# A change to a kernel

A Trainium2 kernel in raw Bass. Each change is traced through the code before it is run; then its result is given, and at the end why.

## The inputs

From the reference program:

~~~python
kernel_name = 'mk_adaln_d1_jaxref_r4_b88a9c'
~~~

The reference program's inputs, by name, type and shape:

~~~text
L0_attn_x: float32 [8, 512, 256]
L0_attn_in_proj_w: float32 [1024, 256]
L0_attn_conv_w: float32 [512, 4]
L0_attn_conv_b: float32 [512]
L0_attn_x_proj_w: float32 [48, 512]
L0_attn_dt_proj_w: float32 [512, 16]
L0_attn_dt_proj_b: float32 [512]
L0_attn_A_log: float32 [512, 16]
L0_attn_D: float32 [512]
L0_attn_out_proj_w: float32 [256, 512]
L0_attn_ln1_w: float32 [256]
L0_attn_ln1_b: float32 [256]
L0_attn_ffn_w1: float32 [512, 256]
L0_attn_ffn_b1: float32 [512]
L0_attn_ffn_w2: float32 [256, 512]
L0_attn_ffn_b2: float32 [256]
L0_attn_ln2_w: float32 [256]
L0_attn_ln2_b: float32 [256]
L0_ffn_gate_w: float32 [256, 8]
L0_ffn_gate_b: float32 [8]
L0_ffn_w1: float32 [8, 256, 1024]
L0_ffn_b1: float32 [8, 1024]
L0_ffn_w2: float32 [8, 1024, 256]
L0_ffn_b2: float32 [8, 256]
L0_c: float32 [8, 256]
L0_wmod: float32 [256, 1536]
~~~

## The kernel

This version passes the check below. Parts that the changes do not touch are left out, as marked.

~~~python
import concourse.bass as bass
from concourse import mybir
from contextlib import ExitStack
B, L, DM = 8, 512, 256
DI, DS, DC, DTR = 512, 16, 4, 16
NE, FF = 8, 1024
P = 128
TT = L // P
FT = DM // P
JT = DI // P
UNITS = JT * DS
SLOT = 2
# ... lines 13 to 16 left out
NSS = 3
ROWS = 256
CAP = B * L + ROWS
NTILE = (2 * B * L + NE * (ROWS - 1)) // ROWS
IDLE_ROW = NE * CAP
# ... lines 22 to 27 stand in the diff
ALU = mybir.AluOpType
ACT = mybir.ActivationFunctionType
AX = mybir.AxisListType
def wait(engine, sem, value):
    if isinstance(value, int) and value <= 0:
        return
    engine.wait_ge(sem, value)
def wait_apart(engine, sem, value, long_done):
    if not isinstance(value, int):
        value = engine.to_reg(value)
    engine.wait_ge(long_done, 1)
    wait(engine, sem, value)
class Ordered:
    def __init__(self, engine, sem, n):
        self.engine, self.sem, self.n, self.at = engine, sem, n, 0
    def done(self, ins):
        self.at += 1
        ins.then_inc(self.sem, 1)
    def settle(self, seq):
        wait(self.engine, self.sem, seq * self.n + self.at)
    def settle_apart(self, seq, long_done):
        wait_apart(self.engine, self.sem, seq * self.n + self.at, long_done)
    def finish(self):
        assert self.at == self.n, (self.at, self.n)
        self.at = 0
def scan_program(nc, t, d, out, keep):
    ident, ones, zero_bias, e_iota8, e_base, count = (
        keep[k] for k in ("ident", "ones", "zero_bias", "e_iota8", "e_base", "count"))
    ctx = ExitStack()
    with ctx:
        def sb(name, shape, dt=F32):
            return ctx.enter_context(nc.sbuf_tensor(name, shape, dt))
        def sem(name):
            return ctx.enter_context(nc.semaphore(name))
        w_in = sb("w_in", [P, FT, 2 * DI])
        w_x = sb("w_x", [P, JT, DTR + 2 * DS])
        w_dt = sb("w_dt", [DTR, DI])
# ... lines 65 to 70 left out
        dt_b = sb("dt_b", [P, JT])
# ... lines 72 to 78 left out
        before = sb("before", [P, P])
        token_no = sb("token_no", [P, 2, TT])
        mod_col = sb("mod_col", [P, 4, B])
        mod_now = sb("mod_now", [P, 4])
        xrow = sb("xrow", [P, TT, DM])
        h_t = sb("h_t", [P, FT, L])
        h_res = sb("h_res", [P, FT, L])
# ... lines 86 to 93 stand in the diff
        c_bc = sb("c_bc", [P, DS, L])
        bx = sb("bx", [P, NBX, 2, L])
        hc = sb("hc", [P, NHC, L])
        yg = sb("yg", [P, JT, L])
        norm = sb("norm", [P, TT, DM])
        h2_t = sb("h2_t", [P, FT, L])
        f1 = sb("f1", [P, JT, L])
        mod_row = sb("mod_row", [P, 4, DM])
        x1 = sb("x1", [P, TT, DM])
# ... lines 103 to 105 left out
        lnv = sb("lnv", [P, TT])
        rstd = sb("rstd", [P, TT])
# ... lines 108 to 110 left out
        lnv0 = sb("lnv0", [P, TT])
        rstd0 = sb("rstd0", [P, TT])
        tmp0 = sb("tmp0", [P, TT])
        logits = sb("logits", [P, TT, NE])
        top_v = sb("top_v", [P, TT, 8])
        top_i = sb("top_i", [P, TT, 8], U32)
        top_f = sb("top_f", [P, TT, 8])
# ... lines 118 to 120 left out
        slot_f = sb("slot_f", [P, TT, NE])
        prod = sb("prod", [P, TT, NE])
        slot_s = sb("slot_s", [P, 2, TT])
        slot_i = sb("slot_i", [P, 2, TT], U32)
# ... lines 125 to 136 left out
        ss = [ctx.enter_context(nc.psum_tensor(f"ss{i}", [P, L], F32)) for i in range(NSS)]
        ysum = ctx.enter_context(nc.psum_tensor("ysum", [P, L], F32))
        fp = [ctx.enter_context(nc.psum_tensor(f"fp{i}", [P, L], F32)) for i in range(2)]
        bp = [ctx.enter_context(nc.psum_tensor(f"bp{i}", [P, L], F32)) for i in range(2)]
# ... lines 141 to 149 left out
        consts_set = sem("consts_set")
        pool_set = sem("pool_set")
        cond_silu = sem("cond_silu")
        mod_full = sem("mod_full")
# ... lines 154 to 161 stand in the diff
        xin_full = sem("xin_full")
        tap_last = sem("tap_last")
        conv_done = sem("conv_done")
        xs_ready = sem("xs_ready")
        zin_full = sem("zin_full")
        z_copied = sem("z_copied")
        z_ready = sem("z_ready")
# ... lines 169 to 175 stand in the diff
        u_ready = sem("u_ready")
        exp_done = sem("exp_done")
# ... lines 178 to 180 left out
        y_summed = sem("y_summed")
        y_read = sem("y_read")
# ... lines 183 to 190 stand in the diff
        f1_full = sem("f1_full")
        f1_copied = sem("f1_copied")
        f1_ready = sem("f1_ready")
        f2_full = sem("f2_full")
        n2_ready = sem("n2_ready")
        x1_ready = sem("x1_ready")
        n3_ready = sem("n3_ready")
# ... lines 198 to 203 left out
        slots_ready = sem("slots_ready")
        v_own = sem("v_own")
        vf_own = sem("vf_own")
# ... lines 207 to 233 stand in the diff
                for dst, src in (
                    (w_mod, t["wmod"].rearrange("(k p) n -> p k n", p=P)),
# ... lines 236 to 239 left out
                    (w_x[:, :, :], t["x_proj_t"].rearrange("(k p) n -> p k n", p=P)),
# ... lines 241 to 279 left out
            def load_bc(g):
                def step(s):
                    wait(sp, hc_ready, s * UNITS - (UNITS - (JT - 1) * DS - 4 * (g + 1)))
                    n = slice(4 * g, 4 * g + 4)
                    for dst, at in ((b_bc, 0), (c_bc, DS)):
                        src = d["bc"][at + 4 * g:at + 4 * g + 4, :].unsqueeze(0).to_broadcast([P, 4, L])
                        sp.dma_start(dst[:, n, :], src).then_inc(bc_loaded[g], 16)
                return step
            def load_res(s):
                wait(sp, x1_stored, 16 * s)
                wait(sp, n3_ready, s)
                wait(sp, h3_ready, s)
                sp.dma_start(x1[:, :, :], t["x"][s, :, :].rearrange("(k p) n -> p k n", p=P)).then_inc(res_loaded, 16)
                sp.dma_start(mod_row[:, :, :],
                             d["mod_rows"][bass.ds(s, 1), :, :].to_broadcast([P, 4, DM])).then_inc(res_loaded, 16)
            def store_x1(s):
# ... lines 296 to 304 stand in the diff
            own = Ordered(pool, p_own, 3)
            def prelude():
# ... lines 307 to 309 left out
                nc.gpsimd.iota(pad_no[:, 1:2].bitcast(U32), [[0, 1]], base=B, channel_multiplier=0).then_inc(pp_own, 1)
                pool.wait_ge(pp_own, 2)
# ... lines 312 to 331 stand in the diff
                    pool.wait_ge(z_ready, s + 1)
                    nc.gpsimd.tensor_tensor(yg[:, j, :], yg[:, j, :], zs[:, j, :], ALU.mult).then_inc(y_gated, 1)
# ... lines 334 to 361 stand in the diff
                    pool.wait_ge(u_ready, JT * s + j + 1)
                if j == 0 and st % 4 == 0:
                    pool.wait_ge(bc_loaded[st // 4], 32 * (s + 1))
                back_to = {0: -2, 1: 0, 2: -4}.get(q, 2 * q - 4)
                wait(pool, scan_done, UNITS * s + back_to)
# ... lines 367 to 376 stand in the diff
        def _(act):
            def prelude():
                act.wait_ge(loaded, 16 * NW)
                act.wait_ge(consts_set, 1)
                nc.scalar.activation(cond_t, cond_t, ACT.Silu).then_inc(cond_silu, 1)
                nc.scalar.preload_act_table_set("natural_log_exp_and_others")
                nc.scalar.activation(a_neg[:, :, :], a_neg[:, :, :], ACT.Exp).then_inc(a_ready, 1)
                act.wait_ge(a_ready, 1)
# ... lines 385 to 397 stand in the diff
                wait(act, zin_full, JT * s)
                act.wait_ge(mod_copied, 2 + s + 1)
                for f in range(FT):
                    nc.scalar.activation(h_t[:, f, :], fp[f][:, :], ACT.Identity, scale=mod_now[:, 2 + f:3 + f],
                                         bias=mod_now[:, f:f + 1]).then_inc(h_ready, 1)
            def tap(j):
                def step(s):
                    if j == 0:
                        wait(act, u_ready, JT * (s - 1))
                        wait(act, y_read, JT * (s - 1))
                    wait_apart(act, xin_full, JT * s + j + 1, consts_set)
                    nc.scalar.activation(xs[:, s % 2, j, :], fp[j % 2][:, :], ACT.Identity,
                                         scale=conv_w[:, j, DC - 1:DC], bias=conv_b[:, j:j + 1]).then_inc(tap_last, 1)
                return step
            def silu_x(s):
                wait_apart(act, conv_done, JT * (s + 1), consts_set)
                nc.scalar.activation(xs[:, s % 2, :, :], xs[:, s % 2, :, :], ACT.Silu).then_inc(xs_ready, 1)
                nc.scalar.preload_act_table_set("natural_log_exp_and_others")
# ... lines 416 to 429 stand in the diff
                act.wait_ge(xproj_full, s + 1)
                wait(act, bc_stored, 16 * s)
# ... lines 432 to 449 stand in the diff
                for f in range(FT):
                    nc.scalar.activation(h2_t[:, f, :], bp[f][:, :], ACT.Identity, scale=ln1_w[:, f:f + 1],
                                         bias=ln1_b[:, f:f + 1]).then_inc(h2_ready, 1)
            def copy_f1(j):
                def step(s):
                    act.wait_ge(f1_full, JT * s + j + 1)
                    if j == 0:
                        wait(act, f2_full, s)
                    nc.scalar.activation(f1[:, j, :], bp[j % 2][:, :], ACT.Identity,
                                         bias=f1_b[:, j:j + 1]).then_inc(f1_copied, 1)
                return step
            def copy_h3(s):
                act.wait_ge(h3t_full, s + 1)
                for f in range(FT):
                    nc.scalar.activation(h2_t[:, f, :], bp[f][:, :], ACT.Identity,
                                         bias=zero_bias[:, 0:1]).then_inc(h3t_ready, 1)
            def decay(s, n):
                for k in range(n * SLOT, (n + 1) * SLOT):
                    j, st = divmod(k, DS)
                    if st == 0:
                        act.wait_ge(dt_ready, JT * s + j + 1)
                    before_it = {0: 0, 1: -2, 2: -1}.get(k, k - 2)
                    wait(act, hc_ready, UNITS * s + before_it)
# ... lines 473 to 487 stand in the diff
            def prelude():
                pe.wait_ge(loaded, 16 * NW)
                pe.wait_ge(cond_silu, 1)
                pe.wait_ge(consts_set, 1)
                for k in range(3):
                    for f in range(FT):
                        last = nc.tensor.matmul(ss[k][0:B, :], cond_t[:, f, :], w_mod[:, f, k * L:(k + 1) * L],
# ... lines 495 to 511 left out
            def in_proj(dst, col):
                for f in range(FT):
                    last = nc.tensor.matmul(dst, w_in[:, f, col:col + P], h_t[:, f, :],
                                            start=(f == 0), stop=(f == FT - 1))
                return last
            def x_in(j):
                def step(s):
                    pe.wait_ge(h_ready, FT * (s + 1))
                    if j >= 2:
                        pe.wait_ge(conv_done, JT * s + j - 1)
                    in_proj(fp[j % 2][:, :], j * P).then_inc(xin_full, 1)
# ... lines 523 to 562 stand in the diff
            def ffn1(j):
                def step(s):
                    pe.wait_ge(h2_ready, FT * (s + 1))
                    if j >= 2:
                        pe.wait_ge(f1_copied, JT * s + j - 1)
                    for f in range(FT):
                        last = nc.tensor.matmul(bp[j % 2][:, :], w_f1[:, f, j * P:(j + 1) * P], h2_t[:, f, :],
# ... lines 570 to 578 stand in the diff
                        nc.tensor.matmul(o, f1[:, j, q * P:(q + 1) * P], w_f2[:, j, :], start=False, stop=False)
# ... lines 580 to 586 stand in the diff
            def gate(s):
                pe.wait_ge(h3t_ready, FT * (s + 1))
                for q in range(TT):
                    o = bp[0][:, q * NE:(q + 1) * NE]
                    nc.tensor.matmul(o, ones[0:1, :], gate_b[0:1, :], start=True, stop=False)
                    for f in range(FT):
                        last = nc.tensor.matmul(o, h2_t[:, f, q * P:(q + 1) * P], w_gate[:, f, :],
                                                start=False, stop=(f == FT - 1))
                last.then_inc(logits_full, 1)
            def rank(s):
# ... lines 597 to 600 left out
            def state_sum(s, n):
                for k in range(n * SLOT, (n + 1) * SLOT):
                    j, st = divmod(k, DS)
                    if st == 0:
                        wait(pe, y_read, JT * s + j)
                    pe.wait_ge(hc_ready, UNITS * s + k + 1)
                    nc.tensor.matmul(ysum[:, :], ident[:, :], hc[:, k % NHC, :], start=(st == 0),
                                     stop=(st == DS - 1)).then_inc(y_summed, 1)
            def prelude_all():
# ... lines 610 to 626 stand in the diff
                pre[0] += 1
                ins.then_inc(v0_own, 1)
                dve.wait_ge(v0_own, pre[0])
            def prelude():
                nc.vector.memset(ones[:, :], 1.0)
                nc.vector.memset(zero_bias[:, :], 0.0)
# ... lines 633 to 643 left out
                for k, part in enumerate((2, 5)):
# ... lines 645 to 647 left out
                    link(nc.vector.tensor_scalar(sgn8[:, k, :], g, 0.0, 2.0, ALU.is_ge, ALU.mult))
                    link(nc.vector.scalar_tensor_tensor(mag8[:, k, :], sgn8[:, k, :], -1.0, mag8[:, k, :],
                                                        ALU.add, ALU.mult))
                link(nc.vector.tensor_tensor(row8[:, 0, :], mag8[:, 0, :], ln2w8, ALU.mult))
                link(nc.vector.tensor_tensor(row8[:, 1, :], mag8[:, 0, :], ln2b8, ALU.mult))
# ... lines 653 to 660 stand in the diff
                o.settle_apart(s, consts_set)
                for q in range(TT):
# ... lines 663 to 692 stand in the diff
            def conv(j):
                def step(s):
                    dve.wait_ge(tap_last, JT * s + j + 1)
                    for k in range(1, DC):
                        dst = xs[:, s % 2, j, k:L]
                        ins = nc.vector.scalar_tensor_tensor(dst, fp[j % 2][:, 0:L - k], conv_w[:, j, DC - 1 - k:DC - k],
                                                             dst, ALU.mult, ALU.add)
                        if k < DC - 1:
                            ins.then_inc(tap_own, 1)
                            dve.wait_ge(tap_own, (JT * s + j) * (DC - 2) + k)
# ... lines 703 to 714 stand in the diff
                    dve.wait_ge(y_summed, UNITS * s + (j + 1) * DS)
                    if j == 0:
                        wait(dve, out_full, s)
                    nc.vector.scalar_tensor_tensor(yg[:, j, :], xs[:, s % 2, j, :], d_skip[:, j:j + 1], ysum[:, :],
                                                   ALU.mult, ALU.add).then_inc(y_read, 1)
# ... lines 720 to 789 stand in the diff
                    dve.wait_ge(bx_ready, PAIRS * s + k // 2 + 1)
                bank = ss[k % NSS][:, :]
                nc.vector.tensor_tensor_scan(bank, bank, bx[:, (k // 2) % NBX, k % 2, :], 0.0,
                                             ALU.mult, ALU.add).then_inc(scan_done, 1)
            def times_c(k, s):
                dve.wait_ge(scan_done, UNITS * s + k + 1)
# ... lines 796 to 798 left out
                nc.vector.tensor_tensor(hc[:, k % NHC, :], ss[k % NSS][:, :], c_bc[:, k % DS, :],
                                        ALU.mult).then_inc(hc_ready, 1)
            def scans(s, n):
                if n == 0:
                    recur(0, s)
                for k in range(n * SLOT, (n + 1) * SLOT):
                    if k + 1 < UNITS:
# ... lines 806 to 815 stand in the diff
    RB = ROWS // P
    MT = FF // P
    STEPS = B * L // ROWS
    ctx = ExitStack()
    with ctx:
        def sb(name, shape, dt=F32):
            return ctx.enter_context(nc.sbuf_tensor(name, shape, dt))
        def ps(name):
            return ctx.enter_context(nc.psum_tensor(name, [P, 512], F32))
        def sem(name):
            return ctx.enter_context(nc.semaphore(name))
# ... lines 827 to 849 left out
        gates = [sb(f"gates{i}", [P, RB, DM]) for i in range(2)]
        hidden = [sb(f"hidden{i}", [P, MT, ROWS]) for i in range(2)]
# ... lines 852 to 962 left out
            def relu(j, par, i):
                act.wait_ge(w1_ready, j + 1)
                if not isinstance(j, int) or j > 1:
                    act.wait_ge(down_full, j - 1)
                for c in range(4):
                    act.wait_ge(up_full, 4 * j + c + 1)
                    for m in (2 * c, 2 * c + 1):
                        last = nc.scalar.activation(hidden[par][:, m, :], up[c][:, (m % 2) * ROWS:(m % 2 + 1) * ROWS],
                                                    ACT.Relu, bias=b1[par][:, m:m + 1])
                    last.then_inc(hidden_ready, 1)
# ... lines 973 to 1138 left out
~~~

## The check

Each version is built for the chip and then run in the instruction-level simulator with its race detector on. The run must end, and the outputs must be finite and agree with the reference within bounds. A version can fail by a data race, a semaphore race, a deadlock, NaN or inf, wrong values, a read of memory that it has not written, or a refusal by the build. The simulator fills memory that was never written with NaN and refuses most reads of bytes that still belong to an earlier tile.

## Change 1, to the kernel above

~~~diff
--- before.py
+++ after.py
@@ -22,6 +22,8 @@
 RW = DM + 2
 LN_EPS_OUT, LN_EPS_IN = 1e-5, 1e-12
 SLOPE = 0.01
+ROOT_GUESS = 0x5F3759DF
+NEWTON = 3
 F32 = mybir.dt.float32
 U32 = mybir.dt.uint32
 I32 = mybir.dt.int32
@@ -86,8 +88,7 @@
         xs = sb("xs", [P, 2, JT, L])
         zs = sb("zs", [P, JT, L])
         x_dbl = sb("x_dbl", [DTR + 2 * DS, L])
-        soft = sb("soft", [P, L])
-        relu_dt = sb("relu_dt", [P, L])
+        relu_dt = sb("relu_dt", [P, 2, L])
         dt = sb("dt", [P, JT, L])
         u = sb("u", [P, JT, L])
         b_bc = sb("b_bc", [P, DS, L])
@@ -154,8 +155,6 @@
         mod_copied = sem("mod_copied")
         a_ready = sem("a_ready")
         rows_ready = sem("rows_ready")
-        ln0_var = sem("ln0_var")
-        ln0_log = sem("ln0_log")
         x_normed = sem("x_normed")
         xt_full = sem("xt_full")
         h_ready = sem("h_ready")
@@ -169,7 +168,6 @@
         xproj_full = sem("xproj_full")
         xdbl_ready = sem("xdbl_ready")
         dt_full = sem("dt_full")
-        abs_taken = sem("abs_taken")
         log_ready = sem("log_ready")
         relu_ready = sem("relu_ready")
         dt_ready = sem("dt_ready")
@@ -183,8 +181,6 @@
         y_gated = sem("y_gated")
         out_full = sem("out_full")
         res_copied = sem("res_copied")
-        ln_var = sem("ln_var")
-        ln_log = sem("ln_log")
         n1_ready = sem("n1_ready")
         n1t_full = sem("n1t_full")
         h2_ready = sem("h2_ready")
@@ -207,27 +203,30 @@
         p_own = sem("p_own")
         a_own = sem("a_own")
         v0_own = sem("v0_own")
+        vt_own = sem("vt_own")
         pp_own = sem("pp_own")
         tap_own = sem("tap_own")
         NW = 26
         block = ctx.enter_context(nc.Block())
-        def program(engine, prelude, front, gates, back, scan, last_front=None):
-            def slots(f, g, k, s):
+        def program(engine, prelude, front, gates, back, tail, scan):
+            def slots(f, g, k, s, e):
                 for n in range(NSLOT):
                     if s is not None:
                         scan(s, n)
-                    for table, seq in ((gates, g), (back, k), (front, f)):
+                    for table, seq in ((gates, g), (tail, e), (back, k), (front, f)):
                         if seq is not None:
                             for step in table.get(n, ()):
                                 step(seq)
             prelude()
-            slots(0, None, None, None)
-            slots(1, 0, None, 0)
-            slots(2, 1, 0, 1)
-            with engine.Fori(0, B - 3) as i:
-                slots(i + 3, i + 2, i + 1, i + 2)
-            slots(None, B - 1, B - 2, B - 1)
-            slots(None, None, B - 1, None)
+            slots(0, None, None, None, None)
+            slots(1, 0, None, 0, None)
+            slots(2, 1, 0, 1, None)
+            slots(3, 2, 1, 2, 0)
+            with engine.Fori(0, B - 4) as i:
+                slots(i + 4, i + 3, i + 2, i + 3, i + 1)
+            slots(None, B - 1, B - 2, B - 1, B - 3)
+            slots(None, None, B - 1, None, B - 2)
+            slots(None, None, None, None, B - 1)
         @block.sync
         def _(sp):
             def prelude():
@@ -296,9 +295,9 @@
                 sp.wait_ge(x1_ready, s + 1)
                 sp.dma_start(out[s, :, :].rearrange("(k p) n -> p k n", p=P), x1[:, :, :]).then_inc(x1_stored, 16)
             program(sp, prelude,
-                    front={0: [load_x], 24: [store_bc], 26: [load_bc(0)], 27: [load_bc(1)],
-                           29: [load_bc(2)], 31: [load_bc(3)]},
-                    gates={}, back={2: [load_res], 20: [store_x1]}, scan=lambda s, n: None)
+                    front={0: [load_x], 25: [store_bc], 26: [load_bc(0)], 28: [load_bc(1)],
+                           30: [load_bc(2)], 31: [load_bc(3)]},
+                    gates={}, back={6: [load_res]}, tail={0: [store_x1]}, scan=lambda s, n: None)
             sp.wait_ge(x1_stored, 16 * B)
         @block.gpsimd
         def _(pool):
@@ -312,20 +311,11 @@
                 for k in range(2):
                     last = nc.gpsimd.tensor_copy(pad_rows[:, k, DM:RW].bitcast(U32), pad_no.bitcast(U32))
                 last.then_inc(pool_set, 1)
-            def softplus(j):
-                def step(s):
-                    par = s % 2
-                    pool.wait_ge(log_ready, s * JT + j + 1)
-                    pool.wait_ge(relu_ready, s * JT + j + 1)
-                    wait(pool, exp_done, (s - 1) * UNITS + (j + 1) * DS)
-                    nc.gpsimd.tensor_tensor(dt[:, j, :], relu_dt[:, :], soft[:, :], ALU.add).then_inc(dt_ready, 1)
+            def times_dt(j):
+                def step(s):
                     pool.wait_ge(dt_ready, s * JT + j + 1)
-                    nc.gpsimd.tensor_tensor(u[:, j, :], dt[:, j, :], xs[:, par, j, :], ALU.mult).then_inc(u_ready, 1)
-                return step
-            def copy_res(s):
-                wait(pool, out_full, s)
-                wait_apart(pool, h_ready, FT * (s + 1), pool_set)
-                nc.gpsimd.tensor_copy(h_res[:, :, :], h_t[:, :, :]).then_inc(res_copied, 1)
+                    nc.gpsimd.tensor_tensor(u[:, j, :], dt[:, j, :], xs[:, s % 2, j, :], ALU.mult).then_inc(u_ready, 1)
+                return step
             def gate_y(j):
                 def step(s):
                     pool.wait_ge(y_read, JT * s + j + 1)
@@ -334,28 +324,33 @@
                 return step
             def row(k):
                 return mod_row[:, k, :].unsqueeze(1).to_broadcast([P, TT, DM])
-            def residual(s):
+            def scale_n2(s):
                 pool.wait_ge(n2_ready, s + 1)
                 pool.wait_ge(res_loaded, 32 * (s + 1))
                 own.done(nc.gpsimd.tensor_tensor(norm[:, :, :], norm[:, :, :], row(0), ALU.mult))
+            def shift_n2(s):
                 own.settle(s)
                 own.done(nc.gpsimd.tensor_tensor(norm[:, :, :], norm[:, :, :], row(1), ALU.add))
+            def residual(s):
                 own.settle(s)
                 nc.gpsimd.tensor_tensor(x1[:, :, :], norm[:, :, :], x1[:, :, :], ALU.add).then_inc(x1_ready, 1)
-            def modulate(s):
+            def scale_n3(s):
                 pool.wait_ge(n3_ready, s + 1)
                 own.done(nc.gpsimd.tensor_tensor(norm[:, :, :], norm[:, :, :], row(2), ALU.mult))
+            def shift_n3(s):
                 own.settle(s)
                 wait(pool, scattered, 16 * 2 * TT * s)
                 nc.gpsimd.tensor_tensor(h3[:, :, 0:DM], norm[:, :, :], row(3), ALU.add).then_inc(h3_ready, 1)
                 own.finish()
-            def scatter(s):
-                wait_apart(pool, slots_ready, s + 1, pool_set)
-                for k in range(2):
-                    for q in range(TT):
+            def scatter(q):
+                def step(s):
+                    if q == 0:
+                        wait_apart(pool, slots_ready, s + 1, pool_set)
+                    for k in range(2):
                         nc.gpsimd.indirect_dma_start(
                             d["region"], bass.IndirectOffsetOnAxis(slot_i[:, k, q:q + 1], 0), h3[:, q, :], None,
                         ).then_inc(scattered, 16)
+                return step
             def products(s, n):
                 q, j, st = n, n * SLOT // DS, n * SLOT % DS
                 if q % (DS // 2) == 0:
@@ -367,10 +362,12 @@
                 nc.gpsimd.tensor_tensor(bx[:, q % NBX, :, :], u[:, j, :].unsqueeze(1).to_broadcast([P, 2, L]),
                                         b_bc[:, st:st + 2, :], ALU.mult).then_inc(bx_ready, 1)
             program(pool, prelude,
-                    front={26: [softplus(0)]},
-                    gates={2: [softplus(1)], 4: [softplus(2)], 6: [softplus(3)], 8: [copy_res],
-                           21: [gate_y(0)], 22: [gate_y(1)], 26: [gate_y(2)]},
-                    back={1: [gate_y(3)], 19: [residual], 24: [modulate], 31: [scatter]},
+                    front={29: [times_dt(0)], 30: [times_dt(1)]},
+                    gates={4: [times_dt(2)], 5: [times_dt(3)],
+                           14: [gate_y(0)], 19: [gate_y(1)], 27: [gate_y(2)]},
+                    back={3: [gate_y(3)], 24: [scale_n2], 25: [shift_n2], 26: [residual], 29: [scale_n3],
+                          30: [shift_n3]},
+                    tail={6: [scatter(0)], 7: [scatter(1)], 8: [scatter(2)], 9: [scatter(3)]},
                     scan=products)
             pool.wait_ge(scattered, 16 * 2 * TT * B)
         @block.scalar
@@ -385,13 +382,6 @@
                 nc.scalar.activation(a_neg[:, :, :], a_neg[:, :, :], ACT.Identity, scale=-1.0,
                                      bias=zero_bias[:, 0:1]).then_inc(a_ready, 1)
                 act.wait_ge(a_ready, 2)
-            def guess(sem_in, n_in, k_in, sem_out, lnv_, rstd_):
-                def step(s):
-                    act.wait_ge(sem_in, n_in * s + k_in)
-                    nc.scalar.activation(rstd_, lnv_, ACT.Ln, bias=zero_bias[:, 0:1]).then_inc(sem_out, 1)
-                    act.wait_ge(sem_out, 2 * (n_in * s + k_in) - 1)
-                    nc.scalar.activation(rstd_, rstd_, ACT.Exp, scale=-0.5, bias=zero_bias[:, 0:1]).then_inc(sem_out, 1)
-                return step
             def hidden(s):
                 act.wait_ge(xt_full, s + 1)
                 wait(act, res_copied, s)
@@ -416,14 +406,13 @@
             def silu_z(s):
                 act.wait_ge(z_copied, JT * (s + 1))
                 nc.scalar.activation(zs[:, :, :], zs[:, :, :], ACT.Silu).then_inc(z_ready, 1)
-                if isinstance(s, int) and s == B - 1:
-                    nc.scalar.preload_act_table_set("natural_log_exp_and_others")
+                nc.scalar.preload_act_table_set("natural_log_exp_and_others")
             def copy_z(j):
                 def step(s):
                     act.wait_ge(zin_full, JT * s + j + 1)
                     if j == 0:
                         wait(act, y_gated, JT * s)
-                    nc.scalar.activation(zs[:, j, :], fp[(1, 1, 1, 0)[j]][:, :], ACT.Identity,
+                    nc.scalar.activation(zs[:, j, :], fp[(1, 0, 1, 0)[j]][:, :], ACT.Identity,
                                          bias=zero_bias[:, 0:1]).then_inc(z_copied, 1)
                 return step
             def copy_xdbl(s):
@@ -432,18 +421,24 @@
                 wait(act, dt_full, JT * s)
                 nc.scalar.activation(x_dbl[:, :], fp[0][0:DTR + 2 * DS, :], ACT.Identity,
                                      bias=zero_bias[0:DTR + 2 * DS, 0:1]).then_inc(xdbl_ready, 1)
-            def softlog(j):
+            def softplus(j):
                 def step(s):
                     act.wait_ge(dt_full, JT * s + j + 1)
-                    wait(act, dt_ready, JT * s + j)
-                    nc.scalar.activation(soft[:, :], fp[(1, 0, 0, 0)[j]][:, :], ACT.Abs,
-                                         bias=dt_b[:, j:j + 1]).then_inc(abs_taken, 1)
-                    act.wait_ge(abs_taken, JT * s + j + 1)
-                    nc.scalar.activation(soft[:, :], soft[:, :], ACT.Exp, scale=-1.0,
+                    wait(act, dt_ready, JT * s + j - 1)
+                    bank = fp[(1, 0, 1, 0)[j]][:, :]
+                    nc.scalar.activation(relu_dt[:, j % 2, :], bank, ACT.Relu, bias=dt_b[:, j:j + 1])
+                    wait(act, exp_done, UNITS * (s - 1) + (j + 1) * DS)
+                    nc.scalar.activation(dt[:, j, :], bank, ACT.Abs, bias=dt_b[:, j:j + 1]).then_inc(relu_ready, 1)
+                    act.wait_ge(relu_ready, JT * s + j + 1)
+                    nc.scalar.activation(dt[:, j, :], dt[:, j, :], ACT.Exp, scale=-1.0,
                                          bias=zero_bias[:, 0:1]).then_inc(a_own, 1)
                     act.wait_ge(a_own, JT * s + j + 1)
-                    nc.scalar.activation(soft[:, :], soft[:, :], ACT.Ln, bias=ones[:, 0:1]).then_inc(log_ready, 1)
-                return step
+                    nc.scalar.activation(dt[:, j, :], dt[:, j, :], ACT.Ln, bias=ones[:, 0:1]).then_inc(log_ready, 1)
+                return step
+            def copy_res(s):
+                wait(act, out_full, s)
+                nc.scalar.activation(h_res[:, :, :], h_t[:, :, :], ACT.Identity,
+                                     bias=zero_bias[:, 0:1]).then_inc(res_copied, 1)
             def hidden2(s):
                 act.wait_ge(n1t_full, s + 1)
                 wait(act, logits_full, s)
@@ -473,15 +468,12 @@
                     nc.scalar.activation(ss[k % NSS][:, :], dt[:, j, :], ACT.Exp, scale=a_neg[:, j, st:st + 1],
                                          bias=zero_bias[:, 0:1]).then_inc(exp_done, 1)
             program(act, prelude,
-                    front={8: [guess(ln0_var, 1, 1, ln0_log, lnv0[:, :], rstd0[:, :])],
-                           12: [hidden], 14: [tap(0)], 15: [tap(1)], 17: [tap(2)], 18: [tap(3)],
-                           20: [silu_x], 23: [copy_xdbl], 25: [softlog(0)]},
-                    gates={1: [softlog(1)], 2: [copy_z(0)], 3: [softlog(2)], 4: [copy_z(1)],
-                           5: [softlog(3)], 6: [copy_z(2)], 7: [copy_z(3)], 20: [silu_z]},
-                    back={6: [guess(ln_var, 3, 1, ln_log, lnv[:, :], rstd[:, :])], 9: [hidden2],
-                          11: [copy_f1(0), copy_f1(1)], 12: [copy_f1(2)], 13: [copy_f1(3)],
-                          18: [guess(ln_var, 3, 2, ln_log, lnv[:, :], rstd[:, :])],
-                          22: [guess(ln_var, 3, 3, ln_log, lnv[:, :], rstd[:, :])], 26: [copy_h3]},
+                    front={14: [hidden], 16: [tap(0)], 17: [tap(1)], 19: [tap(2)], 20: [tap(3)],
+                           22: [silu_x], 25: [copy_xdbl], 27: [softplus(0)], 28: [softplus(1)]},
+                    gates={2: [softplus(2)], 3: [softplus(3)], 5: [copy_z(0)], 6: [copy_z(1)],
+                           10: [copy_res], 11: [copy_z(2)], 12: [copy_z(3)], 13: [silu_z]},
+                    back={12: [hidden2], 14: [copy_f1(0)], 15: [copy_f1(1)], 16: [copy_f1(2)], 17: [copy_f1(3)]},
+                    tail={0: [copy_h3]},
                     scan=decay)
         @block.tensor
         def _(pe):
@@ -523,40 +515,45 @@
                 return step
             def z_in(j):
                 def step(s):
-                    if j == 0:
-                        pe.wait_ge(relu_ready, JT * s + 1)
-                    elif j == 3:
-                        pe.wait_ge(relu_ready, JT * s + JT)
+                    if j < 2:
+                        pe.wait_ge(relu_ready, JT * s + j + 3)
                     else:
-                        pe.wait_ge(z_copied, JT * s + j)
-                    in_proj(fp[(1, 1, 1, 0)[j]][:, :], DI + j * P).then_inc(zin_full, 1)
-                return step
-            def x_proj(s):
-                pe.wait_ge(xs_ready, s + 1)
-                for j in range(JT):
-                    last = nc.tensor.matmul(fp[0][0:DTR + 2 * DS, :], w_x[:, j, :], xs[:, s % 2, j, :],
-                                            start=(j == 0), stop=(j == JT - 1))
-                last.then_inc(xproj_full, 1)
+                        pe.wait_ge(z_copied, JT * s + j - 1)
+                    in_proj(fp[(1, 0, 1, 0)[j]][:, :], DI + j * P).then_inc(zin_full, 1)
+                return step
+            def x_proj(half):
+                def step(s):
+                    if half == 0:
+                        pe.wait_ge(xs_ready, s + 1)
+                    for j in (2 * half, 2 * half + 1):
+                        last = nc.tensor.matmul(fp[0][0:DTR + 2 * DS, :], w_x[:, j, :], xs[:, s % 2, j, :],
+                                                start=(j == 0), stop=(j == JT - 1))
+                    if half == 1:
+                        last.then_inc(xproj_full, 1)
+                return step
             def dt_proj(j):
                 def step(s):
                     pe.wait_ge(xdbl_ready, s + 1)
                     if j >= 2:
-                        pe.wait_ge(relu_ready, JT * s + j)
-                    nc.tensor.matmul(fp[(1, 0, 0, 0)[j]][:, :], w_dt[:, j * P:(j + 1) * P], x_dbl[0:DTR, :],
+                        pe.wait_ge(relu_ready, JT * s + j - 1)
+                    nc.tensor.matmul(fp[(1, 0, 1, 0)[j]][:, :], w_dt[:, j * P:(j + 1) * P], x_dbl[0:DTR, :],
                                      start=True, stop=True).then_inc(dt_full, 1)
                 return step
-            def out_proj(s):
-                pe.wait_ge(y_gated, JT * (s + 1))
-                pe.wait_ge(res_copied, s + 1)
-                wait(pe, slots_ready, s)
-                for q in range(TT):
+            def out_proj(q):
+                def step(s):
+                    if q == 0:
+                        pe.wait_ge(y_gated, JT * (s + 1))
+                        pe.wait_ge(res_copied, s + 1)
+                        wait(pe, slots_ready, s)
                     o = bp[q // 2][:, (q % 2) * DM:(q % 2 + 1) * DM]
                     for j in range(JT):
                         nc.tensor.matmul(o, yg[:, j, q * P:(q + 1) * P], w_out[:, j, :], start=(j == 0), stop=False)
                     for f in range(FT):
                         last = nc.tensor.matmul(o[:, f * P:(f + 1) * P], h_res[:, f, q * P:(q + 1) * P], ident[:, :],
                                                 start=False, stop=(f == FT - 1))
-                last.then_inc(out_full, 1)
+                    if q == TT - 1:
+                        last.then_inc(out_full, 1)
+                return step
             def turn_n1(s):
                 pe.wait_ge(n1_ready, s + 1)
                 transposes(norm, bp).then_inc(n1t_full, 1)
@@ -570,9 +567,10 @@
                                                 start=(f == 0), stop=(f == FT - 1))
                     last.then_inc(f1_full, 1)
                 return step
-            def ffn2(s):
-                pe.wait_ge(f1_ready, s + 1)
-                for q in range(TT):
+            def ffn2(q):
+                def step(s):
+                    if q == 0:
+                        pe.wait_ge(f1_ready, s + 1)
                     o = bp[q // 2][:, (q % 2) * DM:(q % 2 + 1) * DM]
                     nc.tensor.matmul(o, ones[0:1, :], f2_b[0:1, :], start=True, stop=False)
                     for j in range(JT):
@@ -580,7 +578,9 @@
                     for f in range(FT):
                         last = nc.tensor.matmul(o[:, f * P:(f + 1) * P], h2_t[:, f, q * P:(q + 1) * P], ident[:, :],
                                                 start=False, stop=(f == FT - 1))
-                last.then_inc(f2_full, 1)
+                    if q == TT - 1:
+                        last.then_inc(f2_full, 1)
+                return step
             def turn_h3(s):
                 pe.wait_ge(h3_ready, s + 1)
                 transposes(h3, bp).then_inc(h3t_full, 1)
@@ -610,17 +610,20 @@
                 prelude()
                 pe.wait_ge(mod_copied, 2)
             program(pe, prelude_all,
-                    front={11: [turn_x], 13: [x_in(0)], 14: [x_in(1)], 16: [x_in(2)], 17: [x_in(3)],
-                           22: [x_proj], 24: [dt_proj(0)]},
-                    gates={0: [dt_proj(1)], 1: [z_in(0)], 2: [dt_proj(2)], 3: [z_in(1)], 4: [dt_proj(3)],
-                           5: [z_in(2)], 6: [z_in(3)]},
-                    back={3: [out_proj], 8: [turn_n1], 10: [ffn1(0), ffn1(1)], 11: [ffn1(2)], 12: [ffn1(3)],
-                          15: [ffn2], 25: [turn_h3], 27: [gate], 29: [rank]},
+                    front={12: [turn_x], 14: [x_in(0)], 15: [x_in(1)], 18: [x_in(2)], 19: [x_in(3)],
+                           22: [x_proj(0)], 23: [x_proj(1)], 25: [dt_proj(0), dt_proj(1)]},
+                    gates={0: [dt_proj(2)], 1: [dt_proj(3)], 2: [z_in(0)], 3: [z_in(1)], 9: [z_in(2)],
+                           10: [z_in(3)]},
+                    back={4: [out_proj(0)], 5: [out_proj(1)], 6: [out_proj(2)], 7: [out_proj(3)],
+                          10: [turn_n1], 12: [ffn1(0)], 13: [ffn1(1)], 14: [ffn1(2)], 15: [ffn1(3)],
+                          17: [ffn2(0), ffn2(1)], 19: [ffn2(2)], 20: [ffn2(3)], 30: [turn_h3]},
+                    tail={0: [gate], 2: [rank]},
                     scan=state_sum)
         @block.vector
         def _(dve):
-            LN = 6
-            own = Ordered(dve, v_own, 3 * LN + 6 + 6 + TT)
+            LN = 5 + 3 * NEWTON
+            own = Ordered(dve, v_own, 3 * LN)
+            own_tail = Ordered(dve, vt_own, 12 + TT)
             own_front = Ordered(dve, vf_own, LN)
             pre = [0]
             def link(ins):
@@ -653,8 +656,8 @@
                 link(nc.vector.tensor_scalar(row8[:, 2, :], mod8[:, 4, :], 1.0, None, ALU.add))
                 link(nc.vector.tensor_copy(row8[:, 3, :], mod8[:, 3, :]))
                 nc.vector.tensor_copy(row8[:, 4, :], mag8[:, 1, :]).then_inc(rows_ready, 1)
-            def row_stats(s, o, src, eps, var_sem, bufs):
-                st_, mv_, lnv_ = bufs[:3]
+            def layer_norm(s, o, src, dst, eps, ready, bufs):
+                st_, mv_, var_, root_, tmp_ = bufs
                 for q in range(TT):
                     last = nc.vector.bn_stats(st_[:, q, :], src(q))
                 o.done(last)
@@ -663,30 +666,31 @@
                     last = nc.vector.bn_aggr(mv_[:, q, :], st_[:, q, :])
                 o.done(last)
                 o.settle(s)
-                nc.vector.tensor_scalar(lnv_[:, :], mv_[:, :, 1], eps, None, ALU.add).then_inc(var_sem, 1)
-            def row_norm(s, o, src, dst, log_sem, log_at, ready, bufs):
-                _, mv_, lnv_, rstd_, tmp_ = bufs
-                dve.wait_ge(log_sem, log_at)
-                o.done(nc.vector.tensor_tensor(tmp_[:, :], rstd_[:, :], rstd_[:, :], ALU.mult))
+                o.done(nc.vector.tensor_scalar(var_[:, :], mv_[:, :, 1], eps, None, ALU.add))
                 o.settle(s)
-                o.done(nc.vector.tensor_tensor(tmp_[:, :], tmp_[:, :], lnv_[:, :], ALU.mult))
+                o.done(nc.vector.tensor_scalar(tmp_[:, :].bitcast(I32), var_[:, :].bitcast(I32), 1, None,
+                                               ALU.logical_shift_right))
                 o.settle(s)
-                o.done(nc.vector.tensor_scalar(tmp_[:, :], tmp_[:, :], -0.5, 1.5, ALU.mult, ALU.add))
+                o.done(nc.vector.tensor_scalar(root_[:, :].bitcast(I32), tmp_[:, :].bitcast(I32), -1.0, float(ROOT_GUESS),
+                                               ALU.mult, ALU.add))
                 o.settle(s)
-                o.done(nc.vector.tensor_tensor(rstd_[:, :], rstd_[:, :], tmp_[:, :], ALU.mult))
-                o.settle(s)
+                for _ in range(NEWTON):
+                    o.done(nc.vector.scalar_tensor_tensor(tmp_[:, :], root_[:, :], -0.5, root_[:, :], ALU.mult, ALU.mult))
+                    o.settle(s)
+                    o.done(nc.vector.tensor_tensor(tmp_[:, :], tmp_[:, :], var_[:, :], ALU.mult))
+                    o.settle(s)
+                    o.done(nc.vector.scalar_tensor_tensor(root_[:, :], tmp_[:, :], 1.5, root_[:, :], ALU.add, ALU.mult))
+                    o.settle(s)
                 for q in range(TT):
-                    last = nc.vector.tensor_scalar(dst(q), src(q), mv_[:, q, 0:1], rstd_[:, q:q + 1],
+                    last = nc.vector.tensor_scalar(dst(q), src(q), mv_[:, q, 0:1], root_[:, q:q + 1],
                                                    ALU.subtract, ALU.mult)
                 last.then_inc(ready, 1)
             back_bufs = (stats, mv, lnv, rstd, tmp)
             front_bufs = (stats0, mv0, lnv0, rstd0, tmp0)
-            def stats_x(s):
+            def norm_x(s):
                 dve.wait_ge(x_loaded, 16 * (s + 1))
-                row_stats(s, own_front, lambda q: xrow[:, q, :], LN_EPS_OUT, ln0_var, front_bufs)
-            def norm_x(s):
-                row_norm(s, own_front, lambda q: xrow[:, q, :], lambda q: xrow[:, q, :],
-                         ln0_log, 2 * (s + 1), x_normed, front_bufs)
+                layer_norm(s, own_front, lambda q: xrow[:, q, :], lambda q: xrow[:, q, :], LN_EPS_OUT,
+                           x_normed, front_bufs)
                 wait(dve, h_ready, FT * s)
                 nc.vector.tensor_copy(mod_now[:, :], mod_col[:, :, s]).then_inc(mod_copied, 1)
                 own_front.finish()
@@ -703,12 +707,10 @@
                         else:
                             ins.then_inc(conv_done, 1)
                 return step
-            def relu(j):
-                def step(s):
-                    dve.wait_ge(abs_taken, JT * s + j + 1)
-                    wait(dve, dt_ready, JT * s + j)
-                    nc.vector.tensor_scalar(relu_dt[:, :], fp[(1, 0, 0, 0)[j]][:, :], dt_b[:, j:j + 1], 0.0,
-                                            ALU.add, ALU.max).then_inc(relu_ready, 1)
+            def add_dt(j):
+                def step(s):
+                    dve.wait_ge(log_ready, JT * s + j + 1)
+                    nc.vector.tensor_tensor(dt[:, j, :], dt[:, j, :], relu_dt[:, j % 2, :], ALU.add).then_inc(dt_ready, 1)
                 return step
             def read_y(j):
                 def step(s):
@@ -720,70 +722,64 @@
                 return step
             def half(q):
                 return bp[q // 2][:, (q % 2) * DM:(q % 2 + 1) * DM]
-            def stats1(s):
+            def norm1(s):
                 dve.wait_ge(out_full, s + 1)
-                row_stats(s, own, half, LN_EPS_IN, ln_var, back_bufs)
-            def norm1(s):
                 wait(dve, h3_ready, s)
-                row_norm(s, own, half, lambda q: norm[:, q, :], ln_log, 6 * s + 2, n1_ready, back_bufs)
+                layer_norm(s, own, half, lambda q: norm[:, q, :], LN_EPS_IN, n1_ready, back_bufs)
             def leaky(s):
                 dve.wait_ge(f1_copied, JT * (s + 1))
                 nc.vector.scalar_tensor_tensor(f1[:, :, :], f1[:, :, :], SLOPE, f1[:, :, :],
                                                ALU.mult, ALU.max).then_inc(f1_ready, 1)
-            def stats2(s):
+            def norm2(s):
                 dve.wait_ge(f2_full, s + 1)
-                row_stats(s, own, half, LN_EPS_IN, ln_var, back_bufs)
-            def norm2(s):
-                row_norm(s, own, half, lambda q: norm[:, q, :], ln_log, 6 * s + 4, n2_ready, back_bufs)
-            def stats3(s):
+                layer_norm(s, own, half, lambda q: norm[:, q, :], LN_EPS_IN, n2_ready, back_bufs)
+            def norm3(s):
                 dve.wait_ge(x1_ready, s + 1)
-                row_stats(s, own, lambda q: x1[:, q, :], LN_EPS_OUT, ln_var, back_bufs)
-            def norm3(s):
-                row_norm(s, own, lambda q: x1[:, q, :], lambda q: norm[:, q, :], ln_log, 6 * s + 6, n3_ready,
-                         back_bufs)
+                layer_norm(s, own, lambda q: x1[:, q, :], lambda q: norm[:, q, :], LN_EPS_OUT, n3_ready, back_bufs)
+                own.finish()
             def top2(s):
                 dve.wait_ge(logits_full, s + 1)
-                own.done(nc.vector.tensor_copy(logits[:, :, :].rearrange("p q e -> p (q e)"), bp[0][:, 0:TT * NE]))
-                own.settle_apart(s, consts_set)
+                own_tail.done(nc.vector.tensor_copy(logits[:, :, :].rearrange("p q e -> p (q e)"), bp[0][:, 0:TT * NE]))
+                own_tail.settle_apart(s, consts_set)
                 for q in range(TT):
                     last = nc.vector.max(top_v[:, q, :], logits[:, q, :])
-                own.done(last)
-                own.settle_apart(s, consts_set)
+                own_tail.done(last)
+                own_tail.settle_apart(s, consts_set)
                 for q in range(TT):
                     last = nc.vector.max_index(top_i[:, q, :], top_v[:, q, :], logits[:, q, :])
-                own.done(last)
-                own.settle(s)
-                own.done(nc.vector.tensor_copy(top_f[:, :, :], top_i[:, :, :]))
-                own.settle(s)
+                own_tail.done(last)
+                own_tail.settle(s)
+                own_tail.done(nc.vector.tensor_copy(top_f[:, :, :], top_i[:, :, :]))
+                own_tail.settle(s)
                 for k, pick in enumerate((pick1, pick2)):
-                    own.done(nc.vector.tensor_tensor(pick[:, :, :], e_iota8[:, :].unsqueeze(1).to_broadcast([P, TT, NE]),
+                    own_tail.done(nc.vector.tensor_tensor(pick[:, :, :], e_iota8[:, :].unsqueeze(1).to_broadcast([P, TT, NE]),
                                                      top_f[:, :, k:k + 1].to_broadcast([P, TT, NE]), ALU.is_equal))
-                own.settle(s)
+                own_tail.settle(s)
                 nc.vector.tensor_tensor(picks[:, :, :], pick1[:, :, :], pick2[:, :, :], ALU.add).then_inc(picks_ready, 1)
             def slots(s):
                 dve.wait_ge(rank_full, s + 1)
                 wait(dve, scattered, 16 * 2 * TT * s)
                 in_tile = bp[1][:, 0:TT * NE].rearrange("p (q e) -> p q e", q=TT)
                 of_tile = bp[1][:, TT * NE:2 * TT * NE].rearrange("p (q e) -> p q e", q=TT)
-                own.done(nc.vector.tensor_tensor(slot_f[:, :, :], in_tile,
+                own_tail.done(nc.vector.tensor_tensor(slot_f[:, :, :], in_tile,
                                                  e_base[:, :].unsqueeze(1).to_broadcast([P, TT, NE]), ALU.add))
-                own.settle(s)
+                own_tail.settle(s)
                 for q in range(TT):
                     nc.vector.tensor_tensor(slot_f[:, q, :], slot_f[:, q, :], count[:, :], ALU.add)
-                    own.done(nc.vector.tensor_tensor(count[:, :], count[:, :], of_tile[:, q, :], ALU.add))
-                    own.settle(s)
+                    own_tail.done(nc.vector.tensor_tensor(count[:, :], count[:, :], of_tile[:, q, :], ALU.add))
+                    own_tail.settle(s)
                 for k, pick in enumerate((pick1, pick2)):
-                    own.done(nc.vector.tensor_tensor(prod[:, :, :], slot_f[:, :, :], pick[:, :, :], ALU.mult))
-                    own.settle(s)
-                    own.done(nc.vector.tensor_reduce(slot_s[:, k, :], prod[:, :, :], AX.X, ALU.add))
-                    own.settle(s)
+                    own_tail.done(nc.vector.tensor_tensor(prod[:, :, :], slot_f[:, :, :], pick[:, :, :], ALU.mult))
+                    own_tail.settle(s)
+                    own_tail.done(nc.vector.tensor_reduce(slot_s[:, k, :], prod[:, :, :], AX.X, ALU.add))
+                    own_tail.settle(s)
                 for k in range(2):
                     nc.vector.tensor_copy(h3[:, :, DM + k].bitcast(U32), token_no[:, k, :])
-                own.done(nc.vector.tensor_copy(slot_i[:, :, :], slot_s[:, :, :]))
-                own.settle(s)
+                own_tail.done(nc.vector.tensor_copy(slot_i[:, :, :], slot_s[:, :, :]))
+                own_tail.settle(s)
                 nc.vector.tensor_scalar(token_no[:, 0, :], token_no[:, 0, :], float(L), None, ALU.add)
                 nc.vector.tensor_scalar(token_no[:, 1, :], token_no[:, 1, :], 1.0, None, ALU.add).then_inc(slots_ready, 1)
-                own.finish()
+                own_tail.finish()
             def recur(k, s):
                 dve.wait_ge(exp_done, UNITS * s + k + 1)
                 if k % 2 == 0:
@@ -806,10 +802,11 @@
                         recur(k + 1, s)
                     times_c(k, s)
             program(dve, prelude,
-                    front={6: [stats_x], 9: [norm_x], 15: [conv(0)], 16: [conv(1)], 18: [conv(2)], 19: [conv(3)], 25: [relu(0)]},
-                    gates={1: [relu(1)], 3: [relu(2)], 5: [relu(3)], 8: [read_y(0)], 16: [read_y(1)], 24: [read_y(2)]},
-                    back={0: [read_y(3)], 4: [stats1], 7: [norm1], 14: [leaky], 16: [stats2], 18: [norm2],
-                          21: [stats3], 23: [norm3], 28: [top2], 30: [slots]},
+                    front={9: [norm_x], 16: [conv(0)], 17: [conv(1)], 19: [conv(2)], 20: [conv(3)],
+                           27: [add_dt(0)], 28: [add_dt(1)]},
+                    gates={2: [add_dt(2)], 3: [add_dt(3)], 8: [read_y(0)], 16: [read_y(1)], 24: [read_y(2)]},
+                    back={1: [read_y(3)], 10: [norm1], 17: [leaky], 22: [norm2], 27: [norm3]},
+                    tail={2: [top2], 4: [slots]},
                     scan=scans)
 def expert_program(nc, t, d, out, keep):
     ident, zero_bias, e_iota8, e_base, count = (keep[k] for k in ("ident", "zero_bias", "e_iota8", "e_base", "count"))
~~~

### Trace

1. Hunks in order.
 - Constants `ROOT_GUESS` and `NEWTON` added. `soft` dropped; `relu_dt` becomes `[P, 2, L]`.
 - Semaphores `ln0_var`, `ln0_log`, `abs_taken`, `ln_var`, `ln_log` go; `vt_own` comes. `program` gains `tail`, one sequence later than `back`.
 - SP: `store_x1` moves to tail 0, `load_res` to back 6.
 - Pool: dt add leaves; `residual`/`modulate` split; `scatter` goes to tail 6 to 9; `copy_res` moves to ACT.
 - ACT: `guess` leaves; `softplus(j)` writes `relu_dt`, `dt`, from `fp[(1,0,1,0)[j]]`.
 - PE: bank choice, waits and slots change; `out_proj`, `ffn2`, `x_proj` split; `gate`, `rank` in tail.
 - DVE: `layer_norm` with Newton on `var_`, `root_`, `tmp_`; `own`, `own_tail`, `own_front` counts; `add_dt` replaces `relu`.

2. `program`. NSLOT lies in the omitted lines; UNITS = 64 and SLOT = 2 with gates up to 31 point to 32. With B = 8: front 0,1,2,3, then i=0..3 gives 4..7. Gates: 0,1,2, loop 3..6, then 7. Back: 0,1, loop 2..5, 6, 7. Tail: 0, loop 1..4, then 5, 6, 7. Scan: 0,1,2, loop 3..6, 7. Every table covers 0..7 once.

3. Ordered counts. `layer_norm` calls `o.done` for bn_stats, bn_aggr, eps, shift, magic: 5, plus 3 per Newton trip: 14 = LN. Final normalise increments `ready`. `own` sees three norms = 42, with `finish` in `norm3`. `top2`: copy, max, max_index, top_f, two picks = 6. `slots`: 1 + 4 + 4 + 1 = 10. Total 16 = 12 + TT. `own_front` 14, finish in `norm_x`. Pool's `own` has scale_n2, shift_n2, scale_n3 = 3. Do back and tail interleave across sequences? Tail s-1 runs on DVE with `vt_own`, back s with `v_own`, so each counter keeps one sequence at a time. Closed by separate semaphores.

4. The integer root. `tmp_ = var_ >> 1` as I32, immediate 1 on a shift. The second op multiplies an int32 view by -1.0 and adds float(0x5F3759DF) = 1597463007 in fp32, output int32. Bits near 2^29 round to 24-bit precision, relative seed error about 64 units of 2^23: negligible. The Trainium skill's VectorE page states integer operands are converted and exact only below 2^24, so the rounding is expected and Newton absorbs it. Seed relative error 3.4%, after three trips near fp32 precision. Newton: tmp = -0.5·y·y, times var, then (tmp + 1.5)·y: correct. Is the shift's immediate passed as an integer 1? It is `1`, and tensor_scalar with one logical op is bit-vector mode; legal.

5. DVE hazards in `layer_norm`. Each Newton op settles before the next; `root_` is overwritten in place only after settle. The last `done` is settled before the normalise. `rstd` and `lnv` are reused next sequence only after many settled ops; reading normalise in norm1 precedes norm2's `root_` write, which is after waits on `f2_full`, itself downstream of `n1_ready`. Norm2 to norm3: `x1_ready` depends on `n2_ready`. For norm1 of s+1 after norm3 of s: `wait(dve, h3_ready, s)` for s+1 means h3_ready ≥ s+1, downstream of n3_ready. But norm1's `out_full` etc. come first anyway. Front: norm_x s+1 overwrites `rstd0` after `x_loaded`, where `load_x` lies in hidden lines; presumably after xt. Closes through `xt_full`, as far as shown.

6. `softplus`. j=0: ACT waits dt_full; `wait(dt_ready, JT*s + j - 1)` guards `relu_dt[:, j % 2]` against add_dt(j-2): count 4s+j-1 says add_dt j-2 finished. Right. relu_dt written with no increment, then Abs into `dt` increments `relu_ready`; ScalarE's queue is strict FIFO, and `log_ready` comes later from the same engine, after an explicit wait on `relu_ready` at Abs completion and `a_own`. Does add_dt, waiting `log_ready`, order the Relu write? In-order completion on ACT covers Relu before Abs. PE's dt_proj(j≥2) waits `relu_ready` ≥ 4s+j-1, meaning step j-2's Abs is done, bank read by Relu and Abs. Good. `exp_done` ≥ 64(s-1)+16(j+1): dt[:, j] of s-1 read by decays. But `u = dt*xs` on Pool reads dt[:, j] too: times_dt(j) s-1 must be done before Abs overwrites. Scan s-1's products for j wait `u_ready`, and exp_done for j needs only dt_ready and hc_ready back k-2; hc_ready implies scan_done implies bx_ready implies u_ready of j. At exp_done 16(j+1) ≥ units st≥3 of j, hc_ready for unit k-3 in j: ordered.

7. Deadlock check in the softplus wait. front 27 softplus(0) of s+1 and 28 softplus(1) run while scan s is at units 54 and 56 (decay done up to 55 and 57 before): exp_done needs 16 and 32 of scan s in ACT's own stream. Slots 2 and 3 of gates s+1 need j=2: 48, j=3: 64 of the previous scan, already issued. Now `u`: times_dt(0) at 29 overwrites u[:,0], with Pool products of j 0 earlier in program order and known complete through the products' `scan_done` waits; times_dt(2) at slot 4 of the next pass, past products 31. Pool scan n=4 precedes gates, products n=16 need u j=2. Pool → ACT u_ready OK. Readers of dt ready: decay j=2 at n=16. Fine.

8. fp banks. Front: tap(j) on fp[j%2]; conv reads fp; x_in(j≥2) waits conv_done 4s+j-1. x_proj writes fp[0] at 22 after xs_ready, past conv. dt_proj(0) → fp[1]: last used by conv(3), done. dt_proj(1) → fp[0] waits xdbl_ready: x_dbl copied out. z_in(0) → fp[1] waits relu_ready 4s+3, i.e. softplus(2)'s read of fp[1]. z_in(1) → fp[0] waits 4s+4: softplus(3). z_in(2) → fp[1] waits z_copied 4s+1; z_in(3) waits 4s+2. Then turn_x at front 12 writes fp; its wait is in omitted lines. PE issues z_in(3) at slot 10; copy_z(2), copy_z(3) read fp[1], fp[0] on ACT at slots 11 and 12. turn_x of the next sequence at slot 12 must wait z_copied; does it? `turn_x` is left out; in the old version z_in(3) at slot 6 and turn_x at 11 used fp likewise, and unchanged hidden text must have guarded copy_z's last read.

9. ACT `hidden` at 14: `res_copied ≥ s` protects h_t for copy_res s-1, at gates 10 in the same ACT stream: fine. copy_res reads h_t of s: written by hidden(s) on ACT, with no direct wait printed. Old code on Pool waited `h_ready`. Between them on ACT, tap(j) waited `xin_full`, which needs PE's `h_ready ≥ FT*(s+1)`: so hidden's completion is known transitively. `out_full ≥ s` protects h_res.

10. bp banks. back s: out_proj at 4 to 7 waits `slots_ready ≥ s`: tail s-1's slots, DVE slot 4, and rank at PE slot 2, gate at slot 0. Order in PE stream: gate 0, rank 2, out_proj 4. Good. bp[0] read by top2 before slots. turn_h3 back 30, copy_h3 tail 0 of the next pass writes h2_t; gate reads it; hidden2 waits `logits_full ≥ s`. copy_h3 overwrites h2_t while ffn2 has read: h3t_full is later in PE order. PE's turn_h3 overwrites bp while norm2 reads: h3_ready downstream. ffn2 overwrites bp[0] and bp[1] while copy_f1 reads: `f1_ready` follows all f1_copied. ffn1(0) into bp[0] after `h2_ready` 2(s+1): hidden2 read both. norm1 reads bp until n1_ready: turn_n1 waits it.

11. Split out_proj: half-bank groups with start at j=0, q=0 and q=1 sequential per bank; group 0 finishes before group 1 starts on PE, with state_sum matmuls to `ysum` between, another bank. x_proj's halves interleave with state_sum on `ysum`; bank fp[0] untouched. `ffn2`: `start=True` for q, complete before the next. Fine.

12. Pool/SP/tail. store_x1 s at tail 0 and load_res s+1 at back 6 of the same pass: load_res waits x1_stored 16s. n3_ready guards norm3's read of x1; h3_ready guards mod_row. scale_n2 waits res_loaded: slot 24 after 6. h3: shift_n3 waits scattered 128·s; slots writes h3 columns DM+k, waits scattered; scatter tail waits slots_ready. turn_h3 reads h3 0:DM; shift_n3 of s+1 overwrites after scatter s, after slots s, after gate. `norm`: scale_n3 reads norm; norm1 next waits h3_ready s. Scatter of slot_i: slots waits scattered ≥128·s.

13. gate_y(j) and read_y cycles. gate_y(0) at Pool slot 14 needs read_y(0), DVE slot 8: y_summed 16 units, before. z_ready: silu_z ACT slot 13. Pool blocks at 14 until ACT decay n=13 done; ACT decay needs hc_ready up to k-2 only. gate_y(1) at 19 against read_y(1) at 16; gate_y(2) 27 vs 24; gate_y(3) back 3 vs read_y(3) back 1. copy_z(0) at gates 5 waits y_gated 4s for zs: gate_y(3) s-1 at Pool slot 3. z_in(2) at 9 waits copy_z. copy_z(0) follows z_in(0) at 2. copy_res at ACT 10 waits out_full s: out_proj(3) of s-1, PE slot 7, needing slots at DVE slot 4, gate_y(3) Pool 3. read_y(0) at DVE 8 waits out_full ≥ s likewise. out_proj needs res_copied ≥ s. PE state_sum at n=8 waits y_read. No cycle found. norm1 at 10 with `h3_ready` s at Pool 30 of the previous pass; turn_n1 PE 10; hidden2 ACT 12; ffn1(0) PE 12; copy_f1(0) ACT 14, ffn1(2) PE 14 waits f1_copied 4s+1: ACT decay n=14 needs hc up to 26, PE behind only n=14 gates; hc comes from DVE, whose recur needs no y_summed, though the omitted `times_c` lines hold an hc-reuse wait; NHC is also omitted. leaky at 17 waits four f1_copied, copy_f1(3) ACT 17 needs ffn1(3) at PE 15, decay(34,35) needs hc_ready 34: DVE scan 17 runs before leaky. norm3 at 27 waits x1_ready, Pool 26; Pool products 26 need scan_done back about 48. Closed.

14. bc order: SP store_bc 25, loads 26, 28, 30, 31; load_bc(0) needs hc_ready 64s-64+64-... at s: 64(s-1)+48+4 = 52 units, DVE 26. Pool products wait bc_loaded. SP's load_res at 6 precedes these. Closed.

15. SBUF space: `soft` (2 KiB) removed, `relu_dt` grew 2 KiB: net zero. Engines: all ops on ACT with bias pointers and PSUM reads are legal; bank conflicts: Relu and Abs read fp on ACT only while DVE no longer reads. ss banks untouched.

16. Weighing. Riskiest new access is ACT's overwrite of `dt[:, j]` and the unincremented Relu into `relu_dt`, closed by `exp_done` and by `log_ready` after the Abs wait. Residual doubts are the hidden turn_x guard and integer conversion in the seed. The forecast is a pass.

Verdict before the run: it passes the check (chance of passing: 70 in 100).

### Result

The version passed the check.

## Why change 1 passed

A near version deadlocked:

~~~text
DeadlockException: Deadlock detected!
simulate(): machine quiescent with 22 timeline(s) still parked — deadlock:
  core 0 I-121: parked on SemWait { wait: SyncWait { sync_type: semaphore, id: 130, ant_name: Some("xdbl_ready"), wait_mode: sem_ge_imm, wait_value: Some(3), wait_reg: None }, receive_overhead_ns: 0 }
  core 0 I-1355: parked on SemWait { wait: SyncWait { sync_type: semaphore, id: 139, ant_name: Some("hc_ready"), wait_mode: sem_ge_imm, wait_value: Some(83), wait_reg: None }, receive_overhead_ns: 8 }
[cut]
~~~

From that version to this one:

~~~diff
--- before.py
+++ after.py
@@ -615,5 +615,5 @@
                     gates={0: [dt_proj(2)], 1: [dt_proj(3)], 2: [z_in(0)], 3: [z_in(1)], 9: [z_in(2)],
                            10: [z_in(3)]},
-                    back={5: [out_proj(0)], 6: [out_proj(1)], 7: [out_proj(2)], 8: [out_proj(3)],
+                    back={4: [out_proj(0)], 5: [out_proj(1)], 6: [out_proj(2)], 7: [out_proj(3)],
                           10: [turn_n1], 12: [ffn1(0)], 13: [ffn1(1)], 14: [ffn1(2)], 15: [ffn1(3)],
                           17: [ffn2(0), ffn2(1)], 19: [ffn2(2)], 20: [ffn2(3)], 30: [turn_h3]},
~~~

The tightest place is `back={4: [out_proj(0)], 5: [out_proj(1)], 6: [out_proj(2)], 7: [out_proj(3)],`. In the code, each slot runs `scan(s, n)` before its tables. `out_full` rises only at `out_proj(3)`. On DVE, `read_y(0)` in slot 8 carries `wait(dve, out_full, s)`. On PE, `state_sum` in slot 8 begins with k = 16, where `wait(pe, y_read, JT * s + j)` needs that `read_y(0)`.

With `out_proj(3)` in slot 7, PE posts `out_full` before it reaches that wait. The near version placed it in slot 8, behind the wait: PE waits for `y_read` 5, DVE for `out_full` 1, and PE cannot reach `out_proj(3)`. This first happens at s = 1 with back sequence 0.

The message fits. DVE has passed k = 17 of scan 1, so `hc_ready` stands at 64 + 18 = 82. The parked wait for 83 is likely ACT's `decay` for k = 21, which asks 64 + 21 - 2. The `xdbl_ready` 3 wait is likely SP's `store_bc` for sequence 2, a consequence. The part of the message shown names neither of the two instructions in the cycle.

The early side also holds: `gate_y(3)` is in Pool slot 3, `rank` in PE slot 2, and `slots` in DVE slot 4 needs no later PE work. The deciding rule, program order on one engine plus these waits, comes from the code.

On a chip. No chip run of this version is shown, and a pass in the simulator leaves that open.

The trace in hindsight. The forecast was right. Step 13 came nearest: it lists `out_proj(3)` in PE slot 7, `read_y(0)` waiting for `out_full`, and state_sum at n=8 waiting for `y_read`, but says "No cycle found" without setting slot 7 against slot 8.

Step 13, "decay n=14 needs hc up to 26": k = 29 asks 27. Step 13, "decay(34,35) needs hc_ready 34": k = 35 asks 33. Step 14, "52 units, DVE 26": the 52nd unit is k = 51, in slot 25. Step 2, "gates up to 31": the `gates` tables end at 27, and slot 31 stands in SP's `front`. Step 12, "load_res waits x1_stored 16s": for sequence s+1, as named there, the count is 16(s+1). None of these changes a conclusion.

Steps 5 and 8 leaned on left-out lines for `load_x` and `turn_x`, step 13 on the unseen `times_c` wait. The run settles, for the simulator, the `turn_x` guard and the rounded integer seed.

To carry over. When a producer is moved between slots of a static per-engine schedule, check that its last increment is issued before the first wait on the same engine that depends, through another engine, on that increment.
